# A change to a kernel

A Trainium2 kernel in raw Bass. Each change is traced through the code before it is run; then its result is given, and at the end why.

## The inputs

From the reference program:

~~~python
kernel_name = 'mk_flamingo_gated_d1_seqx_r8_a998d9'
~~~

The reference program's inputs, by name, type and shape:

~~~text
x: float32 [4, 256, 256]
ctx_1024: float32 [4, 256, 128]
g_xattn: float32 [1]
g_ffn: float32 [1]
L0_xattn_in_proj_w: float32 [256, 128]
L0_xattn_conv_w: float32 [256, 4]
L0_xattn_conv_b: float32 [256]
L0_xattn_x_proj_w: float32 [40, 256]
L0_xattn_dt_proj_w: float32 [256, 8]
L0_xattn_dt_proj_b: float32 [256]
L0_xattn_A_log: float32 [256, 16]
L0_xattn_D: float32 [256]
L0_ffn_gate_w: float32 [256, 8]
L0_ffn_w0: float32 [8, 256, 512]
L0_ffn_w1: float32 [8, 256, 512]
L0_ffn_wo: float32 [8, 512, 256]
L0_ffn_decoder_segment_ids: int32 [4, 256]
L0_ffn_decoder_positions: int32 [4, 256]
~~~

## The kernel

This version passes the check below. Parts that the changes do not touch are left out, as marked.

~~~python
from contextlib import ExitStack
import numpy as np
import concourse.bass as bass
from concourse import mybir
F32 = mybir.dt.float32
F32R = mybir.dt.float32r
I32 = mybir.dt.int32
U32 = mybir.dt.uint32
ALU = mybir.AluOpType
ACT = mybir.ActivationFunctionType
AX_X = mybir.AxisListType.X
P = 128
B, L, DX = 4, 256, 256
DM, DI, DS, DC, DR = 128, 256, 16, 4, 8
E, MH, TOPK = 8, 512, 2
TOK = B * L
NBLK = TOK // P
NQ = 2
QB = B // NQ
QT = QB * L
QBLK = QT // P
# ... lines 22 to 26 left out
TURN_X_AT, X_OUT_AT, BASE_AT, BASE_OUT_AT = (24, 36), (29, 41), (30, 42), (35, 47)
ADD_X_AT, ADD_GZ_AT, X2_OUT_AT = (48, 49), (50, 51), (55, 56)
ADD_NEXT_AT = 59
ROUTER_AT, LOGITS_AT, STATS_AT = 57, 60, (56, 57, 59)
# ... lines 31 to 40 left out
COLS = SLOTS + SLOTS % 2
BC_HI, BC_LO = 32, 64
RING = 4
C_RING = 4
def build(nc, x, ctx_1024, g_xattn, g_ffn, in_proj_w, conv_w, conv_b, x_proj_w, dt_proj_w, dt_proj_b,
          A_log, D, gate_w, w0, w1, wo, out):
    stack = ExitStack()
    with stack:
        def sb(name, shape, dt=F32):
            return stack.enter_context(nc.sbuf_tensor(name, shape, dt))
        def sem(name):
            return stack.enter_context(nc.semaphore(name))
# ... lines 53 to 66 left out
        sp_relu, sp_ln, sp_rest = ([early_part(QT) for h in range(2)] for _ in range(3))
# ... lines 68 to 74 left out
        free_W1 = sb("free_W1", [P, 6, 2, MH])
        BC = sb("BC", [P, NQ, QT], F32R)
# ... lines 77 to 82 left out
        sel = sb("sel", [P, 2 * DS], F32R)
# ... lines 84 to 92 left out
        at_xs = nc.sbuf_base
        xs = sb("xs", [P, NBLK, DX])
        x_cols = xs[:, :, :].rearrange("p t (d k) -> p t k d", k=2)
        z_cols = zs.rearrange("p t (l r) -> p t r l", r=2)
# ... lines 97 to 102 stand in the diff
        dtw_sb = sb("dtw_sb", [P, 2, DR])
        dtwT = sb("dtwT", [DR, 2, P])
        convw = sb("convw", [P, 2, DC])
        cols = sb("cols", [P, 3, 2])
        neg_id = sb("neg_id", [P, P])
        gates = sb("gates", [P, 2])
        tg = sb("tg", [P, 2])
        stats = sb("stats", [P, 2, NBLK, 6])
        mv = sb("mv", [P, 2, NBLK, 2])
        vare = sb("vare", [P, 2, NBLK])
        std = sb("std", [P, 2, NBLK])
        rstd = sb("rstd", [P, 2, NBLK])
        nmr = sb("nmr", [P, NBLK])
        gate_sb = sb("gate_sb", [P, 2, E])
        lg = sb("lg", [P, QT])
        xproj_sb = lg[0:DR + 2 * DS, 0:DX]
        diag_D = lg[:, DX:2 * DX].rearrange("p (h e) -> p h e", h=2)
        ended = lg[:, 0:SLOTS * E].rearrange("p (s e) -> p s e", e=E)
        gc, gc_gz = sb("gc", [P, 2, E]), sb("gc_gz", [P, 2, E])
# ... lines 122 to 158 left out
        sp_exp = [dA[:, h, :] for h in range(2)] + [tapwT[:, h, :, :].rearrange("p k e -> p (k e)") for h in range(2)]
# ... lines 160 to 167 left out
        slot_id = overlay("slot_id", [P, NQ * TOPK * QBLK, COLS], at_hC + 2 * DX * 4)
# ... lines 169 to 171 left out
        WO_hi, WO_lo = ([overlay(f"{n}{i}", [P, 4, DX], at + b * 4 * DX * 4) for i, at in enumerate((at_u, at_xs))]
# ... lines 173 to 176 left out
        y_tile = [lg[:, i * DX:(i + 1) * DX] for i in range(2)]
        dt_w = xT[:, 0, :].rearrange("p (h e) -> p h e", h=2)
        PD = [stack.enter_context(nc.psum_tensor(f"PD{i}", [P, 512], F32)) for i in range(2)]
        PU = [stack.enter_context(nc.psum_tensor(f"PU{i}", [P, 512], F32)) for i in range(2)]
        PY = stack.enter_context(nc.psum_tensor("PY", [P, 2, QT], F32))
        PZ = [stack.enter_context(nc.psum_tensor(f"PZ{i}", [P, 512], F32)) for i in range(2)]
# ... lines 183 to 189 stand in the diff
        CONV = bank[1]
        DRAW = [bank[i] for i in (6, 7, 6, 7)]
        XD = [bank[i][0:BC_LO + 2 * DS, :] for i in (4, 7)]
        DEC, BCR = bank[0:2], bank[2:4]
        LOGITS, RANKS = ((bank[7], bank[7]), (bank[0], bank[1])), bank[2]
        TABLE = bank[3]
        SPLIT = [bank[i] for i in (4, 0, 1, 4)]
        x_rows = nc.dram_tensor("x_rows", [TOK, DX], F32, kind="Internal").ap()
        ld = {n: sem("ld_" + n) for n in ("ctx", "inw", "convw", "small", "cols", "gate", "A", "x0", "x1", "gates", "w0", "w1", "wo")}
        consts = sem("consts")
        tapw_ok, ctxT_ps, ctxT_ok, ctxT_act, tapT_ps, tapT_ok = map(sem, ("tapw_ok", "ctxT_ps", "ctxT_ok", "ctxT_act", "tapT_ps", "tapT_ok"))
        smallT_ps, small_ok, Aexp_ok, Aneg_ok, sel_ok = map(sem, ("smallT_ps", "small_ok", "Aexp_ok", "Aneg_ok", "sel_ok"))
        tanh_ok, stats_ok, ln_var, rstd_ok, nmr_ok, zs_ok = map(sem, ("tanh_ok", "stats_ok", "ln_var", "rstd_ok", "nmr_ok", "zs_ok"))
        inwT_ps_ok, inwT_ok, xi_ps = map(sem, ("inwT_ps_ok", "inwT_ok", "xi_ps"))
        taps_ok = {(q, h): sem(f"taps_ok{q}{h}") for q, h in ((0, 0), (1, 0), (1, 1))}
        conv_ps, u_ok, xd_ps, dt_ok, bc_hi, bc_lo, draw_ps, abs_ok, relu_ok, sp_exp_ok, sp_ln_ok, one_plus, rest_ok = map(
            sem, ("conv_ps", "u_ok", "xd_ps", "dt_ok", "bc_hi", "bc_lo", "draw_ps", "abs_ok", "relu_ok", "sp_exp_ok", "sp_ln_ok",
                  "one_plus", "rest_ok"))
        delta_ok, du_ok = sem("delta_ok"), sem("du_ok")
        delta_ps, delta_copied, du_pool = map(sem, ("delta_ps", "delta_copied", "du_pool"))
        dec_clear, b_ps, c_ps, c_ok = sem("dec_clear"), sem("b_ps"), sem("c_ps"), sem("c_ok")
        diag_ok, gz_ok, x2_ps, logits_ok = sem("diag_ok"), sem("gz_ok"), sem("x2_ps"), sem("logits_ok")
        exp_done, dbu_done, scan_done, hc_done, y_done = map(sem, ("exp_done", "dbu_done", "scan_done", "hc_done", "y_done"))
        row_f_ok = sem("row_f_ok")
        x_stored, row_hot_ok, slot_id_ok, table_ps, y_at_ok, x_at_ok = map(
            sem, ("x_stored", "row_hot_ok", "slot_id_ok", "table_ps", "y_at_ok", "x_at_ok"))
        x2_ok, stats2_ok, ln_var2, rstd2_ok, nmr2_ok, xn_ok, logit_ps = map(
            sem, ("x2_ok", "stats2_ok", "ln_var2", "rstd2_ok", "nmr2_ok", "xn_ok", "logit_ps"))
        gc_ok, xT_turned, xT_kept, base_ps, base_kept = map(
            sem, ("gc_ok", "xT_turned", "xT_kept", "base_ps", "base_kept"))
        route, mask_ok, rank_ps, egap_ok, slots_ok = map(
            sem, ("route", "mask_ok", "rank_ps", "egap_ok", "slots_ok"))
        W_hi_ok, W_lo_pool, W_lo_dve, xT_split = map(sem, ("W_hi_ok", "W_lo_pool", "W_lo_dve", "xT_split"))
        W_lo_ps, W_lo_act, last_hc, mask_sum = map(sem, ("W_lo_ps", "W_lo_act", "last_hc", "mask_sum"))
        w_hi_ok, w_lo_ok = sem("w_hi_ok"), sem("w_lo_ok")
# ... lines 225 to 231 stand in the diff
                  "y_ps", "y_sb"))
        y_out = [sem("y_out0"), sem("y_out1")]
# ... lines 234 to 239 stand in the diff
        def hi_part(i):
            w, e, k = SPLITS[i]
            return (W0_hi, W1_hi)[w][:, e, k, :]
# ... lines 243 to 246 left out
        def _(sp):
            sp.dma_start(ctx_sb.rearrange("p (b r) d -> p b r d", r=2), ctx_1024.rearrange("b (p r) d -> p b r d", p=P)).then_inc(ld["ctx"], 16)
            sp.dma_start(inw, in_proj_w.rearrange("(p h) d -> p h d", p=P)).then_inc(ld["inw"], 16)
            for q in range(NQ):
                sp.dma_start(xs[:, q * QBLK:(q + 1) * QBLK, :].rearrange("p (b r) d -> p b r d", r=2),
                             x[q * QB:(q + 1) * QB].rearrange("b (p r) d -> p b r d", p=P)).then_inc(ld[f"x{q}"], 16)
            sp.dma_start(gate_sb[:, :, :], gate_w.rearrange("(p k) e -> p k e", p=P)).then_inc(ld["gate"], 16)
            sp.dma_start(Aneg[:, :, :], A_log.rearrange("(p h) n -> p h n", p=P)).then_inc(ld["A"], 16)
# ... lines 255 to 291 left out
        def _(pool):
# ... lines 293 to 303 left out
            pool.affine_select(out=before[:, :], in_=before[:, :], compare_op=ALU.is_gt, fill=-1.0, base=0,
                               pattern=[[1, P]], channel_multiplier=-1).then_inc(consts, 1)
            pool.memset(carry[:, :, 0:1], 0.0).then_inc(consts, 1)
            for tab, pattern in ((iota_e, [[0, QBLK], [1, E]]), (iota_c, [[0, 1], [1, COLS]]), (iota_k, [[0, E], [P, NBLK]]),
                                 (iota_s, [[1, SLOTS], [0, E]])):
                pool.iota(tab[:, :, :], pattern=pattern, base=0, channel_multiplier=0,
                          allow_small_or_imprecise_dtypes=True).then_inc(consts, 1)
            pool.iota(iota_row[:, :], pattern=[[1, P]], base=0, channel_multiplier=0,
                      allow_small_or_imprecise_dtypes=True).then_inc(consts, 1)
            for q in range(NQ):
                pool.iota(result_id[:, q, :, :].rearrange("p k (b r) -> p k b r", r=2), pattern=[[0, TOPK], [L, QB], [1, 2]], base=q * QT + 1,
                          channel_multiplier=2, allow_small_or_imprecise_dtypes=True).then_inc(consts, 1)
            pool.iota(spare_id[:, :], pattern=[[0, 1]], base=TOK + 1, channel_multiplier=1,
                      allow_small_or_imprecise_dtypes=True).then_inc(consts, 1)
            pool.memset(neg_id[:, :], 0.0).then_inc(neg_ok, 1)
# ... lines 319 to 333 stand in the diff
                pool.wait_ge(W_hi_ok, i + 1)
                pool.tensor_tensor(lo_part(i), whole_part(i), hi_part(i), ALU.subtract).then_inc(W_lo_pool, 1)
            def times_C(at, end):
                for n in range(at, end):
# ... lines 338 to 342 left out
                    pool.tensor_tensor(hC[:, n % 2, :], states[:, n % RING, :], C_rep[:, pair % C_RING, :], ALU.mult).then_inc(hc_done, 1)
# ... lines 344 to 346 left out
            drive_input(2)
# ... lines 348 to 374 left out
        def _(act):
            act.dma_start(convw[:, :, :], conv_w.rearrange("(p h) k -> p h k", p=P)).then_inc(ld["convw"], 16)
            act.dma_start(xproj_sb[:, :], x_proj_w).then_inc(ld["small"], 16)
            act.dma_start(dtw_sb[:, :, :], dt_proj_w.rearrange("(p h) r -> p h r", p=P)).then_inc(ld["small"], 16)
            for v, vec in enumerate((conv_b, dt_proj_b, D)):
                act.dma_start(cols[:, v, :], vec.rearrange("(p h) -> p h", p=P)).then_inc(ld["cols"], 16)
            act.preload_act_table_set("natural_log_exp_and_others")
            act.wait_ge(inwT_ps_ok, 1)
            act.activation(inwT, inwT_ps, ACT.Copy).then_inc(inwT_ok, 1)
            act.wait_ge(ctxT_ps, 2 * QB * NQ)
            act.wait_ge(ctxT_ok, 1)
            act.activation(ctxT[:, QB:, DC - 1:].rearrange("p b (l r) -> p b r l", r=2),
                           bank[5].rearrange("p (b r l) -> p b r l", b=QB, r=2), ACT.Copy).then_inc(ctxT_act, 1)
# ... lines 388 to 414 stand in the diff
                    act.activation(xn[:, i, :], xs[:, i, :], ACT.Identity, bias=nmr[:, i:i + 1],
                                   scale=rstd[:, 1, i:i + 1]).then_inc(xn_ok, 1)
            def x2_out(b):
# ... lines 418 to 424 stand in the diff
                    act.wait_ge(xT_turned, 2 * q + k + 1)
                    if q:
                        act.wait_ge(base_ps, q)
                    act.activation(xT[:, k, :], PZ[k][:, :], ACT.Copy).then_inc(xT_kept, 1)
            def base_out(q):
                act.wait_ge(base_ps, q + 1)
                act.activation(base[:, q * QBLK:(q + 1) * QBLK, :].rearrange("p t e -> p (t e)"), PZ[0][:, 0:QBLK * E], ACT.Copy).then_inc(base_kept, 1)
            def upper(i):
                act.activation(hi_part(i), whole_part(i), ACT.Copy).then_inc(W_hi_ok, 1)
            def silu_u(c):
                q, h = divmod(c, 2)
                act.wait_ge(ld["cols"], 16 * 3)
                if c == 1:
                    act.wait_ge(conv_ps, 1)
                else:
                    act.wait_ge(taps_ok[q, h], DC - 1)
                act.activation(u[:, q, h, :], CONV if c == 1 else u[:, q, h, :], ACT.Silu, bias=cols[:, 0, h:h + 1]).then_inc(u_ok, 1)
# ... lines 442 to 458 stand in the diff
            def positive(c):
                act.wait_ge(draw_ps, c + 1)
                act.activation(sp_relu[c], DRAW[c], ACT.Relu, bias=cols[:, 1, c % 2:c % 2 + 1]).then_inc(relu_act, 1)
            def plus_one(c):
                act.wait_ge(relu_act, c)
                act.wait_ge(sp_exp_ok, c + 1)
                act.activation(DRAW[c], sp_exp[c], ACT.Identity, bias=1.0).then_inc(one_plus, 1)
            def exponent(c):
                act.wait_ge(abs_ok, c + 1)
                act.activation(sp_exp[c], sp_exp[c], ACT.Exp, scale=-1.0).then_inc(sp_exp_ok, 1)
            def logarithm(c):
                act.wait_ge(sp_exp_ok, c + 1)
                if c >= 2:
                    act.wait_ge(rest_ok, c + 1)
                act.activation(sp_ln[c], sp_exp[c], ACT.Ln, bias=1.0).then_inc(sp_ln_ok, 1)
            def rows_hi(q):
                act.wait_ge(xd_ps, q + 1)
                act.wait_ge(consts, 3)
                act.activation(BC[0:BC_LO + 2 * DS, q, :], XD[q], ACT.Copy).then_inc(bc_hi, 1)
            def decay(at, end):
                for n in range(at, end):
                    q, pair, h = n // (2 * DS), n // 2, n % 2
                    if n in X_OUT_AT:
                        x_out(X_OUT_AT.index(n))
                    if n in BASE_OUT_AT:
                        base_out(BASE_OUT_AT.index(n))
                    if n in DELTA_AT:
                        delta_out(2 + DELTA_AT.index(n))
                    if n == ROOT_AT:
                        root(0)
                    if n in X2_OUT_AT:
                        x2_out(X2_OUT_AT.index(n))
                    if n in SPLIT_AT:
                        if n == SPLIT_AT[0]:
# ... lines 493 to 499 stand in the diff
                        upper(EARLY + UPPER_AT.index(n))
                    if h == 0:
                        act.wait_ge(c_ps, pair + 1)
# ... lines 503 to 509 stand in the diff
                                   delta[2 * q + h].rearrange("p (b l) -> p b l", b=QB)[:, :, 1:L],
                                   ACT.Exp, scale=Aneg[:, h, pair % DS:pair % DS + 1]).then_inc(exp_done, 1)
            def root(q):
                cut = slice(q * QBLK, (q + 1) * QBLK)
                act.wait_ge(stats2_ok, (q + 1) * (2 * QBLK + 1))
                act.activation(std[:, 1, cut], vare[:, 1, cut], ACT.Ln).then_inc(ln_var2, 1)
# ... lines 516 to 537 stand in the diff
            magnitude(2)
# ... lines 539 to 545 stand in the diff
            magnitude(3)
            decay(10, 12)
            exponent(3)
            plus_one(3)
            decay(12, 16)
            logarithm(3)
            decay(16, NT)
            act.wait_ge(exp_done, NT)
            act.preload_act_table_set("silu_and_others")
            for i in (QBLK, QBLK + 2, QBLK + 1, QBLK + 3):
                silu_z(i)
# ... lines 557 to 600 left out
            def y_out_of_bank(s, i, reused):
# ... lines 602 to 604 left out
                act.activation(y_tile[i], bank[7][:, i * DX:(i + 1) * DX], ACT.Copy,
                               scale=w_at[:, bass.ds(s, 1)]).then_inc(y_sb, 1)
# ... lines 607 to 628 left out
            y_out_of_bank(SLOTS - 2, SLOTS % 2, 16 * ((SLOTS - 2) // 2))
            hidT_out(SLOTS - 1, (SLOTS - 1) % 2)
            y_out_of_bank(SLOTS - 1, (SLOTS - 1) % 2, 16 * ((SLOTS - 1) // 2))
# ... lines 632 to 639 stand in the diff
            pe.wait_ge(ld["inw"], 16)
            for h in range(2):
                mm = pe.transpose(inwT_ps[:, h * P:(h + 1) * P], inw[:, h, :], ident[:, :])
            mm.then_inc(inwT_ps_ok, 1)
            pe.wait_ge(tapw_ok, DC)
            for k in range(DC):
                mm = pe.transpose(bank[7][:, k * P:(k + 1) * P], tapw[:, 1, k, :], ident[:, :])
            mm.then_inc(tapT_ps, 1)
            def channels(q, h):
                pe.matmul(XI[q, h].rearrange("p (b l) -> p b l", b=QB), inwT[:, h * P:(h + 1) * P], ctxT[:, q * QB:(q + 1) * QB, DC - 1:],
                          start=True, stop=True).then_inc(xi_ps, 1)
# ... lines 651 to 658 left out
            for h in range(2):
                mm = pe.transpose(xprojT_ps[h], xproj_sb[:, :].rearrange("k (e h) -> k h e", h=2)[:, h, :], ident[0:DR + 2 * DS, 0:DR + 2 * DS])
            mm.then_inc(smallT_ps, 1)
            channels(1, 1)
            pe.wait_ge(dtwT_ok, 1)
            for h in range(2):
                mm = pe.matmul(dt_w_ps[:, h * DI:(h + 1) * DI], xproj_sb[0:DR, :].rearrange("k (e h) -> k h e", h=2)[:, h, :],
                               dtwT[:, :, :].rearrange("r h e -> r (h e)"), start=(h == 0), stop=(h == 1))
            mm.then_inc(dt_w_made, 1)
            pe.wait_ge(tapT_ok, 1)
            for k in range(DC):
                mm = pe.matmul(CONV.rearrange("p (b l) -> p b l", b=QB), tapwT[:, 1, k, :],
                               ctxT[:, 0:QB, k:k + L], start=(k == 0), stop=(k == DC - 1))
            mm.then_inc(conv_ps, 1)
            def x_dbl(q):
                for h in range(2):
                    mm = pe.matmul(XD[q], xprojT[:, h, :], u[:, q, h, :], start=(h == 0), stop=(h == 1))
                mm.then_inc(xd_ps, 1)
# ... lines 677 to 695 stand in the diff
                    pe.wait_ge(c_ok, pair)
                pe.matmul(BCR[pair % 2], sel[:, pair % DS:pair % DS + 1].to_broadcast((P, P)), BC[:, pair // DS, :], start=True, stop=True).then_inc(b_ps, 1)
            def spread_C(pair):
                pe.wait_ge(bc_lo, pair // DS + 1)
                if pair:
                    pe.wait_ge(dbu_done, 2 * pair)
                pe.matmul(BCR[(pair + 1) % 2], sel[:, DS + pair % DS:DS + pair % DS + 1].to_broadcast((P, P)), BC[:, pair // DS, :], start=True, stop=True).then_inc(c_ps, 1)
            def sum_states(n):
                q, m, h = n // (2 * DS), n // 2 % DS, n % 2
# ... lines 705 to 713 left out
                pe.matmul(PY[:, h, :], ident[:, :], hC[:, n % 2, :], start=False, stop=(m == DS - 1)).then_inc(y_done, 1)
            def through(at, end):
                for n in range(at, end):
# ... lines 717 to 720 left out
                    if ahead + 1 < NT // 2 and n % 2 == 0:
                        spread_B(ahead + 1)
            def delta_sum(c):
                pe.wait_ge(rest_ok, c + 1)
                pe.wait_ge(neg_ok, 2)
                pe.matmul(DRAW[c], ident[:, :], sp_relu[c], start=True, stop=False)
# ... lines 727 to 737 stand in the diff
                    mm.then_inc(xT_turned, 1)
            def base_logits(q):
                pe.wait_ge(xT_kept, 2 * q + 2)
                pe.wait_ge(gc_ok, 1)
                for r in range(QBLK):
                    for k in range(2):
                        mm = pe.matmul(PZ[0][:, r * E:(r + 1) * E], xT[:, k, r * P:(r + 1) * P], gc[:, k, :], start=(k == 0), stop=(k == 1))
                mm.then_inc(base_ps, 1)
            def add_x(q, r):
# ... lines 747 to 750 left out
                else:
                    pe.wait_ge(base_kept, NQ)
                for l in range(2):
# ... lines 754 to 766 stand in the diff
                        pe.wait_ge(x2_ok, QB)
                    for r in range(QBLK):
                        at = h * 64 + r * E
                        mm = pe.matmul(LOGITS[q][h][:, at:at + E], z_cols[:, q * QBLK + 2 * (r // 2) + h, r % 2, :],
                                       gc_gz[:, h, :], start=True, stop=True)
                    mm.then_inc(logit_ps, 1)
            def ranks():
                pe.wait_ge(mask_ok, 1)
                pe.matmul(RANKS[:, 0:E * NBLK], before[:, :], mask[:, :, :].rearrange("p e t -> p (e t)"), start=True, stop=False)
                pe.wait_ge(mask_sum, 1)
                pe.matmul(RANKS[:, 0:E * NBLK], ones[:, :], upto[:, :, :].rearrange("p e t -> p (e t)"), start=False, stop=False)
                pe.matmul(RANKS[:, E * NBLK:E * NBLK + E], ones[:, :], upto[:, :, NBLK - 1], start=False, stop=True).then_inc(rank_ps, 1)
# ... lines 779 to 792 stand in the diff
            through(0, RAW_AT)
            pe.wait_ge(bc_lo, 2)
            delta_raw(3)
            through(RAW_AT, SUM_AT[0] + 1)
            delta_sum(2)
            through(SUM_AT[0] + 1, SUM_AT[1] + 1)
            delta_sum(3)
# ... lines 800 to 807 left out
            at = BASE_AT[1] + 1
            for r in range(QB):
                through(at, ADD_X_AT[r] + 1)
                add_x(0, r)
                at = ADD_X_AT[r] + 1
            for r in range(QB):
                through(at, ADD_GZ_AT[r] + 1)
                add_gz(0, r)
                at = ADD_GZ_AT[r] + 1
            through(at, ROUTER_AT + 1)
            router(0)
            at = ROUTER_AT + 1
# ... lines 820 to 847 left out
            for j in range(n):
                if j % 4 == 0:
                    pe.wait_ge(row_hot_ok, j // 4 + 1)
                mm = pe.matmul(TABLE[:, 0:COLS], row_hot[:, j, :], slot_id[:, j, :], start=(j == 0), stop=(j == n - 1))
# ... lines 852 to 854 left out
            for j in range(n):
                mm = pe.matmul(bank[5][:, 0:2 * COLS].rearrange("p (i s) -> p i s", i=2), row_hot[:, j, :], slot_w[:, :, j, :], start=(j == 0), stop=(j == n - 1))
            mm.then_inc(w_at_ps, 1)
            pe.wait_ge(slots_ok, 1)
            def x_turn(s, i, loaded):
# ... lines 860 to 862 left out
                for k in range(2):
                    mm = pe.transpose(bank[6][:, i * DX + k * P:i * DX + (k + 1) * P], x_tile[i][:, k * P:(k + 1) * P], ident[:, :])
                mm.then_inc(xT_ps, 1)
            def product(hi, lo, dest, i, expert, done, split=None):
                terms = [(x, w, k) for x, w in ((xT_hi, hi), (xT_hi, lo), (xT_lo, hi)) for k in range(2)]
                for n, (x, w, k) in enumerate(terms):
                    if split is not None and n == 4:
                        pe.wait_ge(xT_split, split)
                    mm = pe.matmul(dest[i][:, :], x[i][:, k, :], w[:, bass.ds(expert, 1), k, :].rearrange("p o m -> p (o m)"),
                                   start=(n == 0), stop=(n == len(terms) - 1))
                mm.then_inc(done, 1)
            def gate(s, i, expert):
# ... lines 875 to 882 left out
            def hid_turn(s, i):
# ... lines 884 to 888 left out
                for k in range(4):
                    mm = pe.transpose(bank[4 + i][:, k * P:(k + 1) * P], hid[:, i, k * P:(k + 1) * P], ident[:, :])
                mm.then_inc(hidT_ps, 1)
            def down(s, i):
# ... lines 893 to 896 left out
                for n, (x, w) in enumerate(((hidT_hi, WO_hi[i]), (hidT_hi, WO_lo[i]), (hidT_lo, WO_hi[i]))):
# ... lines 898 to 901 left out
                    for k in range(4):
                        mm = pe.matmul(bank[7][:, i * DX:(i + 1) * DX], x[:, k, :], w[:, k, :],
# ... lines 904 to 933 left out
            gate(SLOTS - 1, 0, last)
# ... lines 935 to 938 left out
        def _(dve):
            dve.memset(ctxT[:, :, 0:DC - 1], 0.0).then_inc(ctxT_ok, 1)
            dve.wait_ge(ld["inw"], 16)
            dve.wait_ge(ld["convw"], 16)
            for k in range(DC):
                dve.tensor_scalar(tapw[:, 1, k, :], inw[:, 1, :], convw[:, 1, k:k + 1], None, ALU.mult).then_inc(tapw_ok, 1)
            dve.wait_ge(ctxT_ps, 2 * QB)
# ... lines 946 to 957 stand in the diff
                dve.wait_ge(stats_ok, base + 2 * QBLK)
                dve.tensor_scalar(vare[:, 0, cut], mv[:, 0, cut, 1], EPS, None, ALU.add).then_inc(stats_ok, 1)
            def first_mean(q):
                cut = slice(q * QBLK, (q + 1) * QBLK)
                dve.wait_ge(rstd_ok, q + 1)
                dve.scalar_tensor_tensor(out=nmr[:, cut], in0=mv[:, 0, cut, 0], scalar=-1.0, in1=rstd[:, 0, cut],
                                         op0=ALU.mult, op1=ALU.mult).then_inc(nmr_ok, 1)
# ... lines 965 to 997 stand in the diff
                    dve.tensor_scalar(sp_rest[c], sp_exp[c], 1.0, None, ALU.add).then_inc(one_plus, 1)
                dve.wait_ge(one_plus, c + 1)
                dve.scalar_tensor_tensor(out=sp_rest[c], in0=sp_rest[c] if c < 2 else DRAW[c], scalar=1.0, in1=sp_exp[c],
# ... lines 1001 to 1027 stand in the diff
                dve.wait_ge(b_ps, pair + 1)
                dve.wait_ge(du_pool if q else du_ok, h + 1)
                if n >= RING:
                    dve.wait_ge(hc_done, n - RING + 1)
                dve.tensor_tensor(states[:, n % RING, :], BCR[pair % 2], du[2 * q + h], ALU.mult).then_inc(dbu_done, 1)
            def scan(n):
                dve.wait_ge(exp_done, n + 1)
                dve.wait_ge(dbu_done, n + 1)
                dve.tensor_tensor_scan(states[:, n % RING, :], DEC[n % 2], states[:, n % RING, :], 0.0,
                                       ALU.mult, ALU.add).then_inc(scan_done, 1)
            def through(at, end):
                for n in range(at, end):
# ... lines 1040 to 1116 left out
            def places():
# ... lines 1118 to 1155 left out
                wide = lambda t: t.rearrange("p (n o) -> p n o", o=1).to_broadcast((P, n, COLS))
                dve.tensor_tensor(slot_w[:, 0, :, :], iota_c[:, :, :].to_broadcast((P, n, COLS)), wide(slot_of[:, :]), ALU.is_equal).then_inc(slot_hot_ok, 1)
                rows_hot(0)
                dve.wait_ge(slot_hot_ok, 1)
                dve.tensor_tensor(slot_id[:, :, :], slot_w[:, 0, :, :].bitcast(F32), wide(result_id[:, :, :, :].rearrange("p q k t -> p (q k t)")), ALU.mult).then_inc(slot_id_ok, 1)
                for j in range(1, 4):
                    rows_hot(j)
                normed(1)
                dve.wait_ge(rstd2_ok, NQ)
# ... lines 1165 to 1178 stand in the diff
            gated(0, 0)
            through(GATE_AT[0], GATE_AT[1])
            gated(0, 1)
# ... lines 1182 to 1289 left out
~~~

## The check

Each version is built for the chip and then run in the instruction-level simulator with its race detector on. The run must end, and the outputs must be finite and agree with the reference within bounds. A version can fail by a data race, a semaphore race, a deadlock, NaN or inf, wrong values, a read of memory that it has not written, or a refusal by the build. The simulator fills memory that was never written with NaN and refuses most reads of bytes that still belong to an earlier tile.

## Change 1, to the kernel above

~~~diff
--- before.py
+++ after.py
@@ -97,6 +97,7 @@
         ident = sb("ident", [P, P])
         ones = sb("ones", [P, P])
         scaled_id = sb("scaled_id", [P, P])
+        mean_mat = sb("mean_mat", [P, P])
         before = sb("before", [P, P])
         Aneg = sb("Aneg", [P, 2, DS])
         xprojT = sb("xprojT", [P, 2, BC_LO + 2 * DS])
@@ -183,7 +184,7 @@
         bank = [PD[0][:, :], PD[1][:, :], PU[0][:, :], PU[1][:, :], PY[:, 0, :], PY[:, 1, :], PZ[0][:, :], PZ[1][:, :]]
         xprojT_ps = [bank[3][:, h * 64:h * 64 + DR + 2 * DS] for h in range(2)]
         dtwT_ps = [bank[3][0:DR, (h + 1) * P:(h + 2) * P] for h in range(2)]
-        gate_sum = bank[3][:, 3 * P + 8:3 * P + 8 + E]
+        gc_ps = bank[3][:, 3 * P:3 * P + 2 * E]
         dt_w_ps = bank[6]
         inwT_ps = bank[0][:, 0:2 * P]
         XI = {(0, 0): bank[0], (1, 0): bank[2], (1, 1): bank[5]}
@@ -225,7 +226,7 @@
         gap_ok = sem("gap_ok")
         neg_ok = sem("neg_ok")
         dtwT_ok, dt_w_made, dt_w_ok, first_tap, base_ok = map(sem, ("dtwT_ok", "dt_w_made", "dt_w_ok", "first_tap", "base_ok"))
-        base_pool, relu_act = sem("base_pool"), sem("relu_act")
+        relu_act, tap_act, gate_ps, gc_gz_ok, gz_id_ok = map(sem, ("relu_act", "tap_act", "gate_ps", "gc_gz_ok", "gz_id_ok"))
         x_in = [sem("x_in0"), sem("x_in1")]
         xT_ps, xT_ok, g_ps, u_ps, silu_ok, hid_ok, hidT_ps, hidT_ok, hidT_split, WO_ok, WO_split, y_ps, y_sb = map(
             sem, ("xT_ps", "xT_ok", "g_ps", "u_ps", "silu_ok", "hid_ok", "hidT_ps", "hidT_ok", "hidT_split", "WO_ok", "WO_split",
@@ -234,6 +235,7 @@
         slot_hot_ok, wts_ok, slot_w_ok, w_at_ps, w_at_ok = map(sem, ("slot_hot_ok", "wts_ok", "slot_w_ok", "w_at_ps", "w_at_ok"))
         stored = sem("stored")
         block = stack.enter_context(nc.Block())
+        u_made = (1, 3, 2, 4)
         def whole_part(i):
             w, e, k = SPLITS[i]
             return (W0, W1)[w][:, e, k, :]
@@ -319,15 +321,19 @@
             pool.wait_ge(neg_ok, 1)
             pool.affine_select(out=neg_id[:, :], in_=neg_id[:, :], compare_op=ALU.not_equal, fill=-1.0, base=0,
                                pattern=[[-1, P]], channel_multiplier=1).then_inc(neg_ok, 1)
+            pool.memset(mean_mat[:, :], -1.0 / DX).then_inc(consts, 1)
             pool.wait_ge(ld["cols"], 16 * 3)
             pool.wait_ge(small_ok, 3)
             for h in range(2):
                 pool.tensor_scalar(diag_D[:, h, :], ident[:, :], cols[:, 2, h:h + 1], None, ALU.mult).then_inc(diag_ok, 1)
-            pool.wait_ge(relu_act, 1)
-            pool.wait_ge(rest_ok, 2)
-            pool.tensor_tensor(sp_relu[1], sp_relu[1], sp_rest[1], ALU.subtract).then_inc(base_pool, 1)
+            pool.wait_ge(tanh_ok, 1)
+            pool.tensor_scalar(scaled_id[:, :], ident[:, :], tg[:, 0:1], None, ALU.mult).then_inc(gz_id_ok, 1)
+            pool.wait_ge(gc_ok, 1)
+            pool.tensor_scalar(gc_gz[:, :, :], gc[:, :, :], tg[:, 0:1], None, ALU.mult).then_inc(gc_gz_ok, 1)
+            pool.wait_ge(Aexp_ok, 1)
+            pool.tensor_scalar(Aneg[:, :, :], Aneg[:, :, :], -1.0, None, ALU.mult).then_inc(Aneg_ok, 1)
             def drive_input(c):
-                pool.wait_ge(delta_copied, c - 1)
+                pool.wait_ge(delta_copied, c)
                 pool.wait_ge(u_ok, 2 * NQ)
                 pool.tensor_tensor(du[c], delta[c], u[:, c // 2, c % 2, :], ALU.mult).then_inc(du_pool, 1)
             def lower(i):
@@ -388,27 +394,23 @@
             act.wait_ge(tapT_ps, 1)
             act.activation(tapwT[:, 1, :, :].rearrange("p k e -> p (k e)"), bank[7], ACT.Copy).then_inc(tapT_ok, 1)
             act.wait_ge(ld["convw"], 16)
-            def start_taps(q, h):
-                act.wait_ge(xi_ps, 2 * q + h - (1 if q else 0) + 1)
-                act.activation(u[:, q, h, :], XI[q, h], ACT.Copy, scale=convw[:, h, DC - 1:DC]).then_inc(first_tap, 1)
+            def start_taps(h):
+                act.wait_ge(xi_ps, h + 2)
+                act.activation(u[:, 1, h, :], XI[1, h], ACT.Copy, scale=convw[:, h, DC - 1:DC]).then_inc(tap_act, 1)
             def root_first(q):
                 cut = slice(q * QBLK, (q + 1) * QBLK)
                 act.wait_ge(stats_ok, (q + 1) * (2 * QBLK + 1))
                 act.activation(std[:, 0, cut], vare[:, 0, cut], ACT.Ln).then_inc(ln_var, 1)
                 act.wait_ge(ln_var, q + 1)
                 act.activation(rstd[:, 0, cut], std[:, 0, cut], ACT.Exp, scale=-0.5).then_inc(rstd_ok, 1)
-            start_taps(0, 0)
-            act.wait_ge(smallT_ps, 1)
-            act.activation(dtwT[:, :, :].rearrange("r h e -> r (h e)"), bank[3][0:DR, P:3 * P], ACT.Copy).then_inc(dtwT_ok, 1)
-            start_taps(1, 0)
             root_first(0)
+            act.wait_ge(xi_ps, 1)
+            act.activation(u[:, 0, 0, :], XI[0, 0], ACT.Copy, scale=convw[:, 0, DC - 1:DC]).then_inc(first_tap, 1)
             act.preload_act_table_set("silu_and_others")
-            start_taps(1, 1)
+            start_taps(0)
+            start_taps(1)
             act.wait_ge(dt_w_made, 1)
             act.activation(dt_w.rearrange("p h e -> p (h e)"), dt_w_ps, ACT.Copy).then_inc(dt_w_ok, 1)
-            for h in range(2):
-                src = xprojT_ps[h][:, DR:DR + 2 * DS].rearrange("p (o n) -> p o n", o=1).to_broadcast((P, 2, 2 * DS))
-                act.activation(xprojT[:, h, BC_HI:].rearrange("p (r n) -> p r n", r=2), src, ACT.Copy).then_inc(small_ok, 1)
             def normed(blocks):
                 act.wait_ge(nmr2_ok, blocks[-1] // QBLK + 1)
                 for i in blocks:
@@ -418,7 +420,7 @@
                 act.wait_ge(x2_ps, b + 1)
                 act.activation(xs[:, 2 * b:2 * b + 2, :].rearrange("p t d -> p (t d)"), PZ[b % QB][:, :], ACT.Copy).then_inc(x2_ok, 1)
             def delta_out(c):
-                act.wait_ge(delta_ps, c - 1)
+                act.wait_ge(delta_ps, c)
                 act.activation(delta[c], DRAW[c], ACT.Copy).then_inc(delta_copied, 1)
             def x_out(q):
                 for k in range(2):
@@ -442,17 +444,15 @@
             def silu_z(i):
                 act.activation(zs[:, i, :], xs[:, i, :], ACT.Silu, bias=nmr[:, i:i + 1],
                                scale=rstd[:, 0, i:i + 1]).then_inc(zs_ok, 1)
+            act.wait_ge(nmr_ok, 1)
+            for i in range(QBLK):
+                silu_z(i)
             silu_u(0)
-            act.wait_ge(nmr_ok, 1)
-            silu_z(0)
-            silu_z(1)
-            silu_u(1)
-            silu_z(2)
-            silu_z(3)
-            silu_u(2)
-            silu_u(3)
             act.wait_ge(ld["gates"], 32)
             act.activation(tg[:, :], gates[:, :], ACT.Tanh).then_inc(tanh_ok, 1)
+            silu_u(2)
+            silu_u(1)
+            silu_u(3)
             def magnitude(c):
                 act.wait_ge(draw_ps, c + 1)
                 act.activation(sp_exp[c], DRAW[c], ACT.Abs, bias=cols[:, 1, c % 2:c % 2 + 1]).then_inc(abs_ok, 1)
@@ -493,7 +493,7 @@
                             act.wait_ge(ld["w1"], 16 * E)
                         if SPLITS[SPLIT_AT.index(n)] == (0, 0, 0):
                             act.wait_ge(ld["w0"], 16 * E)
-                            act.wait_ge(delta_copied, 2)
+                            act.wait_ge(delta_copied, 3)
                             act.wait_ge(one_plus, 2 * NQ)
                         upper(SPLIT_AT.index(n))
                     if n in UPPER_AT:
@@ -503,7 +503,10 @@
                         if pair >= C_RING:
                             act.wait_ge(hc_done, 2 * (pair - C_RING + 1))
                         act.activation(C_rep[:, pair % C_RING, :], BCR[(pair + 1) % 2], ACT.Copy).then_inc(c_ok, 1)
-                    act.wait_ge(delta_copied if q else delta_ok, h + 1)
+                    if n:
+                        act.wait_ge(delta_copied, 2 * q + h)
+                    else:
+                        act.wait_ge(delta_ok, 1)
                     if n >= 2:
                         act.wait_ge(scan_done, n - 1)
                     act.activation(DEC[n % 2].rearrange("p (b l) -> p b l", b=QB)[:, :, 1:L],
@@ -516,22 +519,22 @@
                 act.wait_ge(ln_var2, q + 1)
                 act.activation(rstd[:, 1, cut], std[:, 1, cut], ACT.Exp, scale=-0.5).then_inc(rstd2_ok, 1)
             act.preload_act_table_set("natural_log_exp_and_others")
-            magnitude(0)
-            exponent(0)
+            act.wait_ge(abs_ok, 1)
+            act.activation(sp_exp[0], sp_exp[0], ACT.Exp, bias=cols[:, 1, 0:1]).then_inc(sp_exp_ok, 1)
             logarithm(0)
-            rows_hi(0)
             act.wait_ge(ld["A"], 16)
             act.activation(Aneg[:, :, :], Aneg[:, :, :], ACT.Exp).then_inc(Aexp_ok, 1)
             magnitude(1)
             exponent(1)
+            rows_hi(0)
+            positive(1)
+            logarithm(1)
             act.wait_ge(Aneg_ok, 1)
             act.wait_ge(dec_clear, 2)
             decay(0, 1)
-            positive(1)
-            logarithm(1)
+            delta_out(1)
             decay(1, 2)
             rows_hi(1)
-            root_first(1)
             decay(2, 3)
             positive(2)
             decay(3, 4)
@@ -539,7 +542,9 @@
             decay(4, 5)
             exponent(2)
             plus_one(2)
-            decay(5, 9)
+            decay(5, 6)
+            root_first(1)
+            decay(6, 9)
             logarithm(2)
             positive(3)
             decay(9, 10)
@@ -632,8 +637,11 @@
         @block.tensor
         def _(pe):
             pe.wait_ge(consts, 2)
-            for _ in range(8):
+            for _ in range(4):
                 pe.matmul(bank[3][:, 0:P], ident[:, :], ident[:, :], start=True, stop=True)
+            pe.wait_ge(consts, 3)
+            for _ in range(2):
+                pe.matmul(bank[3], ident[:, :], BC[:, 0, :].bitcast(F32), start=True, stop=True)
             pe.wait_ge(ld["ctx"], 16)
             for t in range(NBLK):
                 pe.transpose(bank[4 + t // 4][:, (t % 4) * P:(t % 4 + 1) * P], ctx_sb[:, t, :], ident[:, :]).then_inc(ctxT_ps, 1)
@@ -677,19 +685,22 @@
             def delta_raw(c):
                 q, to = divmod(c, 2)
                 for h in range(2):
-                    pe.wait_ge(u_ok, 2 * q + h + 1)
+                    pe.wait_ge(u_ok, u_made[h] if not q else 4)
                     mm = pe.matmul(DRAW[c], dt_w[:, h, to * P:(to + 1) * P], u[:, q, h, :], start=(h == 0), stop=(h == 1))
                 mm.then_inc(draw_ps, 1)
+            pe.wait_ge(ld["gate"], 16)
+            pe.wait_ge(small_ok, 3)
+            pe.wait_ge(consts, 17)
+            for k in range(2):
+                at = gc_ps[:, k * E:(k + 1) * E]
+                pe.matmul(at, ident[:, :], gate_sb[:, k, :], start=(k == 0), stop=False)
+                for j in range(2):
+                    mm = pe.matmul(at, mean_mat[:, :], gate_sb[:, j, :], start=False, stop=(k == 1 and j == 1))
+            mm.then_inc(gate_ps, 1)
             pe.wait_ge(dt_w_ok, 1)
             delta_raw(0)
-            pe.wait_ge(small_ok, 3)
+            delta_raw(1)
             x_dbl(0)
-            delta_raw(1)
-            pe.wait_ge(ld["gate"], 16)
-            pe.wait_ge(consts, 4)
-            for k in range(2):
-                mm = pe.matmul(gate_sum, ones[:, :], gate_sb[:, k, :], start=(k == 0), stop=(k == 1))
-            mm.then_inc(smallT_ps, 1)
             def spread_B(pair):
                 pe.wait_ge(bc_lo, pair // DS + 1)
                 if pair:
@@ -727,11 +738,20 @@
                 pe.matmul(DRAW[c], neg_id[:, :], sp_rest[c], start=False, stop=False)
                 pe.wait_ge(sp_ln_ok, c + 1)
                 pe.matmul(DRAW[c], ident[:, :], sp_ln[c], start=False, stop=True).then_inc(delta_ps, 1)
+            def first_delta_sum(c):
+                pe.wait_ge(neg_ok, 2)
+                pe.wait_ge(relu_act, c)
+                pe.wait_ge(abs_ok, c + 1)
+                pe.matmul(DRAW[c], ident[:, :], sp_relu[c], start=True, stop=False)
+                pe.wait_ge(sp_ln_ok, c + 1)
+                pe.matmul(DRAW[c], ident[:, :], sp_ln[c], start=False, stop=False)
+                pe.wait_ge(rest_ok, c + 1)
+                pe.matmul(DRAW[c], neg_id[:, :], sp_rest[c], start=False, stop=True).then_inc(delta_ps, 1)
             def turn_x(q):
                 if q:
                     pe.wait_ge(base_kept, q)
                 else:
-                    pe.wait_ge(delta_copied, 2)
+                    pe.wait_ge(delta_copied, 3)
                 for k in range(2):
                     for r in range(QBLK):
                         mm = pe.transpose(PZ[k][:, r * P:(r + 1) * P], x_cols[:, q * QBLK + r, k, :], ident[:, :])
@@ -754,13 +774,14 @@
                     pe.matmul(PZ[r][:, l * DX:(l + 1) * DX], ident[:, :], xs[:, q * QBLK + 2 * r + l, :], start=(l == 0), stop=False)
             def add_gz(q, r):
                 pe.wait_ge(gz_ok, 2 * q + 2)
+                pe.wait_ge(gz_id_ok, 1)
                 x2 = PZ[r][:, :].rearrange("p (l e h) -> p l h e", l=2, h=2)
                 for l in range(2):
                     for h in range(2):
                         mm = pe.matmul(x2[:, l, h, :], z_cols[:, q * QBLK + 2 * r + h, l, :], scaled_id[:, :], start=False, stop=(l == 1 and h == 1))
                 mm.then_inc(x2_ps, 1)
             def router(q):
-                pe.wait_ge(gc_ok, 3)
+                pe.wait_ge(gc_gz_ok, 1)
                 for h in range(2):
                     pe.wait_ge(gz_ok, 2 * q + h + 1)
                     if not q:
@@ -779,14 +800,13 @@
             pe.wait_ge(sel_ok, 1)
             pe.wait_ge(consts, 7)
             spread_B(0)
+            first_delta_sum(1)
             pe.wait_ge(gc_ok, 1)
             spread_C(0)
+            spread_B(1)
             pe.wait_ge(relu_ok, 1)
-            pe.wait_ge(abs_ok, 1)
             delta_raw(2)
-            spread_B(1)
-            pe.wait_ge(relu_act, 1)
-            pe.wait_ge(abs_ok, 2)
+            pe.wait_ge(delta_copied, 1)
             x_dbl(1)
             spread_C(1)
             spread_B(2)
@@ -946,12 +966,12 @@
             dve.tensor_copy(ctxT[:, 0:QB, DC - 1:].rearrange("p b (l r) -> p b r l", r=2),
                             bank[4].rearrange("p (b r l) -> p b r l", b=QB, r=2)).then_inc(ctxT_ok, 1)
             dve.memset(xprojT[:, :, 0:BC_HI], 0.0).then_inc(small_ok, 1)
-            def first_stats(q):
+            def first_stat(i):
+                dve.wait_ge(ld[f"x{i // QBLK}"], 16)
+                dve.bn_stats(stats[:, 0, i, :], xs[:, i, :]).then_inc(stats_ok, 1)
+            def first_variance(q):
                 base = q * (2 * QBLK + 1)
                 cut = slice(q * QBLK, (q + 1) * QBLK)
-                dve.wait_ge(ld[f"x{q}"], 16)
-                for i in range(q * QBLK, (q + 1) * QBLK):
-                    dve.bn_stats(stats[:, 0, i, :], xs[:, i, :]).then_inc(stats_ok, 1)
                 dve.wait_ge(stats_ok, base + QBLK)
                 for i in range(q * QBLK, (q + 1) * QBLK):
                     dve.bn_aggr(mv[:, 0, i, :], stats[:, 0, i, :]).then_inc(stats_ok, 1)
@@ -965,33 +985,39 @@
             def taps(q, h):
                 q_u = u[:, q, h, :].rearrange("p (b l) -> p b l", b=QB)
                 xi = XI[q, h].rearrange("p (b l) -> p b l", b=QB)
-                dve.wait_ge(first_tap, 2 * q + h - (1 if q else 0) + 1)
+                if q:
+                    dve.wait_ge(tap_act, h + 1)
+                else:
+                    dve.wait_ge(first_tap, 1)
                 for back in range(1, DC):
                     if back > 1:
                         dve.wait_ge(taps_ok[q, h], back - 1)
+                    if back == 2 and not q:
+                        dve.wait_ge(smallT_ps, 1)
+                        dve.tensor_copy(dtwT[:, :, :].rearrange("r h e -> r (h e)"), bank[3][0:DR, P:3 * P]).then_inc(dtwT_ok, 1)
                     dve.scalar_tensor_tensor(out=q_u[:, :, back:], in0=xi[:, :, 0:L - back], scalar=convw[:, h, DC - 1 - back:DC - back],
                                              in1=q_u[:, :, back:], op0=ALU.mult, op1=ALU.add).then_inc(taps_ok[q, h], 1)
-            first_stats(0)
+            for i in range(QBLK):
+                first_stat(i)
+            first_variance(0)
+            first_mean(0)
             taps(0, 0)
-            first_mean(0)
             taps(1, 0)
+            for h in range(2):
+                src = xprojT_ps[h][:, DR:DR + 2 * DS].rearrange("p (o n) -> p o n", o=1).to_broadcast((P, 2, 2 * DS))
+                dve.tensor_copy(xprojT[:, h, BC_HI:].rearrange("p (r n) -> p r n", r=2), src).then_inc(small_ok, 1)
             taps(1, 1)
-            def centred_gate():
-                dve.wait_ge(smallT_ps, 2)
-                dve.wait_ge(small_ok, 3)
-                dve.scalar_tensor_tensor(out=gc[:, :, :], in0=gate_sum.rearrange("p (o e) -> p o e", o=1).to_broadcast((P, 2, E)), scalar=-1.0 / DX,
-                                         in1=gate_sb[:, :, :], op0=ALU.mult, op1=ALU.add).then_inc(gc_ok, 1)
-                dve.wait_ge(gc_ok, 1)
-                dve.wait_ge(tanh_ok, 1)
-                dve.tensor_scalar(gc_gz[:, :, :], gc[:, :, :], tg[:, 0:1], None, ALU.mult).then_inc(gc_ok, 1)
-                dve.tensor_scalar(scaled_id[:, :], ident[:, :], tg[:, 0:1], None, ALU.mult).then_inc(gc_ok, 1)
+            dve.wait_ge(gate_ps, 1)
+            dve.tensor_copy(gc[:, :, :].rearrange("p k e -> p (k e)"), gc_ps).then_inc(gc_ok, 1)
             def rows_lo(q):
                 dve.wait_ge(bc_hi, q + 1)
                 rows = slice(BC_LO, BC_LO + 2 * DS)
                 dve.tensor_tensor(BC[rows, q, :], XD[q][rows, :], BC[rows, q, :], ALU.subtract).then_inc(bc_lo, 1)
             def relu(c):
-                dve.wait_ge(abs_ok, c + 1)
+                dve.wait_ge(draw_ps, c + 1)
                 dve.tensor_scalar(sp_relu[c], DRAW[c], cols[:, 1, c % 2:c % 2 + 1], 0.0, ALU.add, ALU.max).then_inc(relu_ok, 1)
+                dve.wait_ge(relu_ok, c + 1)
+                dve.scalar_tensor_tensor(out=sp_exp[c], in0=sp_relu[c], scalar=-2.0, in1=DRAW[c], op0=ALU.mult, op1=ALU.add).then_inc(abs_ok, 1)
             def rounding(c):
                 if c < 2:
                     dve.wait_ge(sp_exp_ok, c + 1)
@@ -1001,27 +1027,24 @@
                                          op0=ALU.subtract, op1=ALU.subtract).then_inc(rest_ok, 1)
             def delta_sum(c):
                 dve.wait_ge(sp_ln_ok, c + 1)
-                if c:
-                    dve.wait_ge(base_pool, 1)
-                else:
-                    dve.wait_ge(base_ok, 1)
+                dve.wait_ge(base_ok, 1)
                 dve.tensor_tensor(delta[c], sp_relu[c], sp_ln[c], ALU.add).then_inc(delta_ok, 1)
             def drive_input(c):
-                dve.wait_ge(delta_ok, c + 1)
+                if c:
+                    dve.wait_ge(delta_copied, c)
+                else:
+                    dve.wait_ge(delta_ok, 1)
                 dve.tensor_tensor(du[c], delta[c], u[:, c // 2, c % 2, :], ALU.mult).then_inc(du_ok, 1)
             relu(0)
-            first_stats(1)
+            first_stat(QBLK)
             for i in range(2):
                 dve.memset(DEC[i].rearrange("p (b l) -> p b l", b=QB)[:, :, 0:1], 0.0).then_inc(dec_clear, 1)
             rounding(0)
             dve.wait_ge(rest_ok, 1)
             dve.tensor_tensor(sp_relu[0], sp_relu[0], sp_rest[0], ALU.subtract).then_inc(base_ok, 1)
             delta_sum(0)
+            drive_input(0)
             rows_lo(0)
-            dve.wait_ge(Aexp_ok, 1)
-            dve.tensor_scalar(Aneg[:, :, :], Aneg[:, :, :], -1.0, None, ALU.mult).then_inc(Aneg_ok, 1)
-            centred_gate()
-            drive_input(0)
             rounding(1)
             def drive(n):
                 q, pair, h = n // (2 * DS), n // 2, n % 2
@@ -1165,14 +1188,17 @@
                 dve.tensor_tensor(gap[:, :], gap[:, :], rstd[:, 1, :], ALU.mult).then_inc(gap_ok, 1)
             drive(0)
             scan(0)
-            delta_sum(1)
+            first_stat(QBLK + 1)
             drive_input(1)
             drive(1)
             through(1, LOW_AT)
             rows_lo(1)
-            first_mean(1)
+            first_stat(QBLK + 2)
+            first_stat(QBLK + 3)
+            first_variance(1)
             through(LOW_AT, 8)
             rounding(2)
+            first_mean(1)
             through(8, 14)
             rounding(3)
             through(14, GATE_AT[0])
~~~

### Trace

1. Hunks in order.
   - `mean_mat` [128,128] F32, 512 B per partition.
   - `gate_sum` becomes `gc_ps`, bank 3, columns 384 to 399.
   - Semaphores: `base_pool` goes; `tap_act`, `gate_ps`, `gc_gz_ok`, `gz_id_ok` come. `u_made` is added.
   - Pool: fills `mean_mat` (`consts`); makes `scaled_id`, `gc_gz`, `Aneg`; loses the `sp_relu[1]` subtract; `drive_input` waits `delta_copied` at c.
   - ACT start: taps reordered; the `dtwT` and `xprojT` copies leave; `delta_out` waits `delta_ps` at c; SiLU order 0, 2, 1, 3.
   - ACT decay: waits and `root_first(1)` move; channel 0 loses `magnitude(0)`.
   - PE: warm-ups with `BC`, gate matmuls, `delta_raw` order, `first_delta_sum(1)`, start of the pair loop.
   - DVE: stats split, `dtwT`/`xprojT` copies, `gc` copy, `relu` writing `sp_exp[0]`, delta 1 removed.

2. `mean_mat` adds 512 B. No total can be formed. It lies between ordinary tensors, and overlay bases such as `at_xs = nc.sbuf_base` are computed.

3. Gate algebra. `gate_sb` holds row 2p+k at [p,k]. For each k, ident gives the row, and two matmuls with -1/256 subtract the sum over all 256 rows divided by 256. That is the centred gate. Do the two halves disturb each other? k=0 starts with `start=True`, which clears the bank's bits; its two additions accumulate. k=1 begins with `start=False` on columns 392 to 399, whose bits are clear, so it overwrites. This is the Trainium skill's first idiom for groups sharing a bank (PSUM page). It does not disturb other data, since only bits are cleared, and `small_ok` 3 follows both `xprojT` reads.

4. `consts` 17. The printed Pool increments are affine 1, carry 1, tables 4, `iota_row` 1, `result_id` 2, spare 1, plus `mean_mat` 1: 11. So 6 are needed in left-out lines 293 to 303. Those lines are hidden; the older PE waits at 2, 4 and 7 fit six followed by the affine as the seventh. The fill comes before Pool waits for `small_ok`, so no cycle runs through it.

5. Warm-up reads `BC[:, 0, :]` on all 128 partitions after `consts` 3. Who wrote it? The memset line is left out. `rows_hi` waits `consts` 3 before writing rows 0 to 95, which fits a whole-tensor memset, but is not proof. The later overwrite in `rows_hi` waits `xd_ps`, behind the PE read. A [128,512] output is one bank.

6. Start-up chain. DVE takes stats 0 to 3 and variance (9 increments), ACT `root_first(0)` waits 9, and `first_mean(0)` follows. ACT waits `xi_ps` 1 and raises `first_tap`; DVE taps(0,0) first trip runs, then waits `smallT_ps` 1 and copies `dtwT`. PE waits `dtwT_ok` only after channels(1,1), so `xi_ps` 3 is available for `start_taps(1)`. `dt_w_made` then frees ACT. No cycle. `tap_act` 1 and 2 match h+1.

7. `xprojT`: DVE memset plus two copies make `small_ok` 3, all on one queue. Columns 32 to 95 take 2×32 values. PE gate matmuls wait 3, and `x_dbl(0)` comes later.

8. `u_ok`: order 0, 2, 1, 3. `delta_raw(0)` waits 1 for h=0 and 3 for h=1; three means u(0,1) is made. q=1 waits 4. SiLU 1 needs `conv_ps`, issued before the gate work. DVE waits `gate_ps` only after all taps, so ACT's taps waits are met. Early `silu_z` follows `nmr_ok` 1. What else lies under `zs` is left out; ACT is already behind `dt_w_made` there. The gates load is issued in hidden lines.

9. Channel 0: r = max(x+b, 0), then sp_exp = x - 2r, and ACT computes exp(x - 2r + b). For x+b>0 this is exp(-(x+b)), otherwise exp(x+b): exp(-|x+b|). DVE waits `relu_ok` 1 between the two instructions, and ACT waits `abs_ok` 1. `magnitude(1)` comes after that wait, so `abs_ok` 2 is ordered. The instruction has one PSUM input. Bias columns were loaded before SiLU 0, which the `draw_ps` chain follows.

10. Is bank 6 overwritten by `delta_raw(2)` while the second DVE instruction reads it? `relu_ok` 1 alone would not cover it, and the `abs_ok` 1 wait is removed. But `first_delta_sum(1)` runs earlier on PE with `pe.wait_ge(abs_ok, c + 1)`, value 2. Closed.

11. Bank 7 in `first_delta_sum(1)`: the ACT readers `magnitude(1)` and `positive(1)` are covered by `abs_ok` 2 and `relu_act` 1. `sp_ln_ok` 2 and `rest_ok` 2 come before decay(0) on ACT and drive(0) on DVE. Then PE runs `spread_C(0)`, giving `c_ps` 1 to decay(0). `delta_out(1)` waits `delta_ps` 1 and gives `delta_copied` 1. `x_dbl(1)`, writing bank 7, waits for it. Later sums give 2 and 3, matching `delta_out(2)` and `delta_out(3)`.

12. Decay waits: n=1 gets 1; n=2 gets 0 but delta 0 was covered at n=0; n=32 gets 2; n=33 gets 3. Pool waits 2 and 3, DVE `drive_input(1)` waits 1, `turn_x` waits 3. All match.

13. `spread_B(1)` now precedes `delta_raw(2)`. It waits `c_ok` 1 from decay(0), whose copy needs `c_ps` 1 and comes after ACT's waits for `Aneg_ok` and `dec_clear`. Bank 3 is drained by that same copy. `spread_C(0)` itself waits `gc_ok` 1, after DVE's read of `gc_ps`. `delta_raw(2)` then serves `positive(2)` before decay(3).

14. `Aneg_ok` is now on Pool, after `tanh_ok`, `gc_ok` and `Aexp_ok`; each has an earlier source: tanh before SiLU 2, `gc` before `relu(0)`, Aexp before `magnitude(1)`. `router` waits `gc_gz_ok` and `add_gz` waits `gz_id_ok`. Pool touches SBUF only.

15. Second statistics: stats 4 to 7 bring `stats_ok` from 9 to 13, variance to 18. `root_first(1)` sits after decay 5, so `exp_done` is 6 there. `first_variance(1)` follows `through(1, LOW_AT)`. If LOW_AT were 7 or 8, scan(6) would need `exp_done` 7 and the two would wait on each other. The value of LOW_AT is left out. A smaller value closes it. `first_mean(1)` is after scan(7), needing ACT decay(6,9), which follows `root_first(1)`. Both tables calls, Ln and Exp, stay inside the natural-log set.

16. DEC memsets hit banks 0 and 1: DVE's `draw_ps` 1 wait implies `u_ok` 3, hence SiLU 1 has read CONV in bank 1. Bank 2 is written only after `bc_lo` 1, behind taps(1,0) on DVE.

17. Nothing printed fails. The riskiest new access is the bank 6 overwrite, closed by the `abs_ok` 2 wait in `first_delta_sum(1)`. What remains rests on hidden values: six hidden `consts` increments, the extent of the BC memset, LOW_AT, space. The forecast is a pass.

Verdict before the run: it passes the check (chance of passing: 80 in 100).

### Result

The version passed the check.

## Why change 1 passed

A near version was refused by the build:

~~~text
ValueError: I-154 (InstTensorScalarPtr): ins[0], tensor 'PU0', is in PSUM, which the Pool engine (nc.gpsimd) cannot read or write, and the compiler refuses it. Issue this instruction on nc.vector or nc.scalar, or give it a tensor in SBUF
  line 1306, in kernel: build(nc, *args, out)
  line 295, in build: @block.gpsimd
  line 331, in _: start_taps(0)
  line 329, in start_taps: pool.tensor_scalar(u[:, 1, h, :], XI[1, h], convw[:, h, DC - 1:DC], None, ALU.mult).then_inc(tap_pool, 1)
~~~

From that version to this one (the hunks that bear on the fault; 9 others are left out):

~~~diff
--- before.py
+++ after.py
@@ -229,5 +227,5 @@
         neg_ok = sem("neg_ok")
         dtwT_ok, dt_w_made, dt_w_ok, first_tap, base_ok = map(sem, ("dtwT_ok", "dt_w_made", "dt_w_ok", "first_tap", "base_ok"))
-        relu_act, tap_pool, pool_stats, gate_ps, xproj_ok, gz_id_ok = map(sem, ("relu_act", "tap_pool", "pool_stats", "gate_ps", "xproj_ok", "gz_id_ok"))
+        relu_act, tap_act, gate_ps, gc_gz_ok, gz_id_ok = map(sem, ("relu_act", "tap_act", "gate_ps", "gc_gz_ok", "gz_id_ok"))
         x_in = [sem("x_in0"), sem("x_in1")]
         xT_ps, xT_ok, g_ps, u_ps, silu_ok, hid_ok, hidT_ps, hidT_ok, hidT_split, WO_ok, WO_split, y_ps, y_sb = map(
@@ -325,24 +323,12 @@
                                pattern=[[-1, P]], channel_multiplier=1).then_inc(neg_ok, 1)
             pool.memset(mean_mat[:, :], -1.0 / DX).then_inc(consts, 1)
-            def start_taps(h):
-                pool.wait_ge(xi_ps, h + 2)
-                pool.tensor_scalar(u[:, 1, h, :], XI[1, h], convw[:, h, DC - 1:DC], None, ALU.mult).then_inc(tap_pool, 1)
-            pool.wait_ge(ld["convw"], 16)
-            start_taps(0)
-            start_taps(1)
-            pool.wait_ge(dt_w_made, 1)
-            pool.tensor_copy(dt_w.rearrange("p h e -> p (h e)"), dt_w_ps).then_inc(dt_w_ok, 1)
-            for h in range(2):
-                src = xprojT_ps[h][:, DR:DR + 2 * DS].rearrange("p (o n) -> p o n", o=1).to_broadcast((P, 2, 2 * DS))
-                pool.tensor_copy(xprojT[:, h, BC_HI:].rearrange("p (r n) -> p r n", r=2), src).then_inc(xproj_ok, 1)
             pool.wait_ge(ld["cols"], 16 * 3)
+            pool.wait_ge(small_ok, 3)
             for h in range(2):
                 pool.tensor_scalar(diag_D[:, h, :], ident[:, :], cols[:, 2, h:h + 1], None, ALU.mult).then_inc(diag_ok, 1)
             pool.wait_ge(tanh_ok, 1)
             pool.tensor_scalar(scaled_id[:, :], ident[:, :], tg[:, 0:1], None, ALU.mult).then_inc(gz_id_ok, 1)
-            pool.wait_ge(gate_ps, 1)
-            pool.tensor_copy(gc[:, :, :].rearrange("p k e -> p (k e)"), gc_ps).then_inc(gc_ok, 1)
             pool.wait_ge(gc_ok, 1)
-            pool.tensor_scalar(gc_gz[:, :, :], gc[:, :, :], tg[:, 0:1], None, ALU.mult).then_inc(gc_ok, 1)
+            pool.tensor_scalar(gc_gz[:, :, :], gc[:, :, :], tg[:, 0:1], None, ALU.mult).then_inc(gc_gz_ok, 1)
             pool.wait_ge(Aexp_ok, 1)
             pool.tensor_scalar(Aneg[:, :, :], Aneg[:, :, :], -1.0, None, ALU.mult).then_inc(Aneg_ok, 1)
@@ -409,4 +395,7 @@
             act.activation(tapwT[:, 1, :, :].rearrange("p k e -> p (k e)"), bank[7], ACT.Copy).then_inc(tapT_ok, 1)
             act.wait_ge(ld["convw"], 16)
+            def start_taps(h):
+                act.wait_ge(xi_ps, h + 2)
+                act.activation(u[:, 1, h, :], XI[1, h], ACT.Copy, scale=convw[:, h, DC - 1:DC]).then_inc(tap_act, 1)
             def root_first(q):
                 cut = slice(q * QBLK, (q + 1) * QBLK)
@@ -415,10 +404,12 @@
                 act.wait_ge(ln_var, q + 1)
                 act.activation(rstd[:, 0, cut], std[:, 0, cut], ACT.Exp, scale=-0.5).then_inc(rstd_ok, 1)
+            root_first(0)
             act.wait_ge(xi_ps, 1)
             act.activation(u[:, 0, 0, :], XI[0, 0], ACT.Copy, scale=convw[:, 0, DC - 1:DC]).then_inc(first_tap, 1)
-            root_first(0)
-            act.wait_ge(smallT_ps, 1)
-            act.activation(dtwT[:, :, :].rearrange("r h e -> r (h e)"), bank[3][0:DR, P:3 * P], ACT.Copy).then_inc(dtwT_ok, 1)
             act.preload_act_table_set("silu_and_others")
+            start_taps(0)
+            start_taps(1)
+            act.wait_ge(dt_w_made, 1)
+            act.activation(dt_w.rearrange("p h e -> p (h e)"), dt_w_ps, ACT.Copy).then_inc(dt_w_ok, 1)
             def normed(blocks):
                 act.wait_ge(nmr2_ok, blocks[-1] // QBLK + 1)
@@ -994,5 +987,5 @@
                 xi = XI[q, h].rearrange("p (b l) -> p b l", b=QB)
                 if q:
-                    dve.wait_ge(tap_pool, h + 1)
+                    dve.wait_ge(tap_act, h + 1)
                 else:
                     dve.wait_ge(first_tap, 1)
@@ -1000,20 +993,30 @@
                     if back > 1:
                         dve.wait_ge(taps_ok[q, h], back - 1)
+                    if back == 2 and not q:
+                        dve.wait_ge(smallT_ps, 1)
+                        dve.tensor_copy(dtwT[:, :, :].rearrange("r h e -> r (h e)"), bank[3][0:DR, P:3 * P]).then_inc(dtwT_ok, 1)
                     dve.scalar_tensor_tensor(out=q_u[:, :, back:], in0=xi[:, :, 0:L - back], scalar=convw[:, h, DC - 1 - back:DC - back],
                                              in1=q_u[:, :, back:], op0=ALU.mult, op1=ALU.add).then_inc(taps_ok[q, h], 1)
-            first_stats(0)
+            for i in range(QBLK):
+                first_stat(i)
+            first_variance(0)
+            first_mean(0)
             taps(0, 0)
-            first_mean(0)
             taps(1, 0)
+            for h in range(2):
+                src = xprojT_ps[h][:, DR:DR + 2 * DS].rearrange("p (o n) -> p o n", o=1).to_broadcast((P, 2, 2 * DS))
+                dve.tensor_copy(xprojT[:, h, BC_HI:].rearrange("p (r n) -> p r n", r=2), src).then_inc(small_ok, 1)
             taps(1, 1)
+            dve.wait_ge(gate_ps, 1)
+            dve.tensor_copy(gc[:, :, :].rearrange("p k e -> p (k e)"), gc_ps).then_inc(gc_ok, 1)
             def rows_lo(q):
                 dve.wait_ge(bc_hi, q + 1)
                 rows = slice(BC_LO, BC_LO + 2 * DS)
                 dve.tensor_tensor(BC[rows, q, :], XD[q][rows, :], BC[rows, q, :], ALU.subtract).then_inc(bc_lo, 1)
-            def magnitude(c):
+            def relu(c):
                 dve.wait_ge(draw_ps, c + 1)
-                dve.tensor_scalar(sp_exp[c], DRAW[c], cols[:, 1, c % 2:c % 2 + 1], 0.0, ALU.add, ALU.abs_max).then_inc(abs_ok, 1)
-            def relu(c):
                 dve.tensor_scalar(sp_relu[c], DRAW[c], cols[:, 1, c % 2:c % 2 + 1], 0.0, ALU.add, ALU.max).then_inc(relu_ok, 1)
+                dve.wait_ge(relu_ok, c + 1)
+                dve.scalar_tensor_tensor(out=sp_exp[c], in0=sp_relu[c], scalar=-2.0, in1=DRAW[c], op0=ALU.mult, op1=ALU.add).then_inc(abs_ok, 1)
             def rounding(c):
                 if c < 2:
~~~

The easiest place to break was the engine chosen for the PSUM drains. The deciding rule, in the message and the Trainium skill's PSUM page, is that Pool cannot access PSUM.

The near version ran `pool.tensor_scalar(u[:, 1, h, :], XI[1, h], ...)`. `XI[1, 0]` is `bank[2]`, which is `PU0`, the tensor named. The build stopped at this first call. Its later Pool copies from `dt_w_ps`, `xprojT_ps[h]` and `gc_ps` break the same rule, though no message reached them.

In the passing version each drain has a legal engine. `act.activation(u[:, 1, h, :], XI[1, h], ACT.Copy, ...)` raises `tap_act`, and DVE waits `dve.wait_ge(tap_act, h + 1)`. ACT copies `dt_w_ps`; DVE copies `xprojT_ps[h]` and `gc_ps`. The instructions this change adds to Pool, for `mean_mat`, `scaled_id`, `gc_gz` and `Aneg`, use only SBUF.

The other new risk is `delta_raw(2)` overwriting `DRAW[0]`'s bank 6 while DVE reads it a second time. `first_delta_sum(1)` waits `abs_ok` at 2 earlier on PE, and `magnitude(1)` can supply the second increment only after ACT's `act.wait_ge(abs_ok, 1)`. Removing that protection was not run.

On a chip. No chip run of this version is shown, and a pass in the simulator leaves that open.

The trace in hindsight. The forecast was right. Step 14 decided the point that the near version missed, "Pool touches SBUF only", and steps 10 and 11 closed the reuse of banks 6 and 7. Steps 2, 4, 5 and 15 rested on left-out lines: the space total, six hidden `consts` increments, the BC memset and `LOW_AT`. The pass settles these for the check: the space fits, `consts` reaches 17, the warm-up reads written memory, and `LOW_AT` does not close the cycle with `root_first(1)`. Step 8 also left open what lies under `zs`; the race detector reported nothing there.

To carry over. When PSUM drains are moved between engines to balance load, resolve each operand alias such as `XI[1, h]` to its bank and confirm that the new engine can access PSUM. Then confirm that the consumer waits on the new engine's semaphore.
